# A change to a kernel

A Trainium2 kernel in raw Bass. Each change is traced through the code before it is run; then its result is given, and at the end why.

## The inputs

From the reference program:

~~~python
kernel_name = 'mk_conv_seq_d2_conv_nchw256_r4_0afe26'
~~~

The reference program's inputs, by name, type and shape:

~~~text
x: float32 [16, 64, 56, 56]
L0_conv_qkv_w: float32 [192, 64]
L0_conv_qkv_b: float32 [192]
L0_conv_logit_scale: float32 [8]
L0_conv_bias_table: float32 [169, 8]
L0_conv_rel_index: int32 [49, 49]
L0_conv_proj_w: float32 [64, 64]
L0_conv_proj_b: float32 [64]
L0_conv_gn1_w: float32 [64]
L0_conv_gn1_b: float32 [64]
L0_conv_gn2_w: float32 [64]
L0_conv_gn2_b: float32 [64]
L0_conv_mlp_gn_w: float32 [64]
L0_conv_mlp_gn_b: float32 [64]
L0_conv_mlp_w1: float32 [256, 64]
L0_conv_mlp_b1: float32 [256]
L0_conv_mlp_w2: float32 [64, 256]
L0_conv_mlp_b2: float32 [64]
L1_conv_w_qkv: float32 [192, 64]
L1_conv_w_proj: float32 [64, 64]
~~~

## The kernel

This version passes the check below. Parts that the changes do not touch are left out, as marked.

~~~python
import concourse.bass as bass
from concourse import mybir
from contextlib import ExitStack
IMAGES, CH, RES, WIN = 16, 64, 56, 7
TOKENS = RES * RES
NWIN = (RES // WIN) ** 2
WTOK = WIN * WIN
GROUPS = RES // WIN
GTOK = TOKENS // GROUPS
H0, D0 = 8, 8
H1, D1 = 4, 16
HID = 256
TABLE = (2 * WIN - 1) ** 2
TILES = -(-TOKENS // 128)
PADTOK = TILES * 128
PAIR = 2 * GTOK
PIECES = 6
STACK = PIECES * D1
SHIFT = 3
EXP_UNITS = TILES * 2
STAGES = 2 * H1
HALF = TOKENS // 2
PV_LAG = 2
STAGE_TILES = ((0, -(-TILES // 2)), (-(-TILES // 2), TILES))
MAX_LEAD, MAX_RATE = 120, 2.04
SHIFT_LAG = 4
def maxima_schedule():
    slots, due = [], None
    for stage in range(STAGES):
        count = 0
        for tile in range(*STAGE_TILES[stage % 2]):
            for chunk in range(GROUPS):
                slots.append((stage, tile, chunk))
                count += 1
                if stage > 0 and count == SHIFT_LAG:
                    slots.append((stage - 1, None, None))
    slots.append((STAGES - 1, None, None))
    return slots
MAXIMA = maxima_schedule()
FINAL_UNITS = [(STAGES - 1) * EXP_UNITS + 34 + 3 * i for i in range(4)]
RING = len(MAXIMA)
def maxima_before(unit):
    return min(RING, MAX_LEAD + int(MAX_RATE * unit))
LN100 = 4.605170185988092
def attention_mlp_kernel(nc, x, qkv0, qkv0_b, logit_scale, table, rel_index, proj0, proj0_b, gn1_w, gn1_b,
                         gn2_w, gn2_b, gnm_w, gnm_b, w1, b1, w2, b2, qkv1, proj1,
                         ident, head_sum, head_spread, group_mean, head_mask, rows, out, scratch_bias, scratch_att, scratch_den,
                         scratch_rden):
    f32, bf16, i32 = mybir.dt.float32, mybir.dt.bfloat16, mybir.dt.int32
    ALU, ACT, AX = mybir.AluOpType, mybir.ActivationFunctionType, mybir.AxisListType
    ctx = ExitStack()
    with ctx:
        def sb(name, shape, dt=f32):
            return ctx.enter_context(nc.sbuf_tensor(name, shape, dt))
        def sem(name):
            return ctx.enter_context(nc.semaphore(name))
# ... lines 57 to 71 left out
        scale_raw, minus_half = vec[:, 15:16], vec[:, 16:17]
        pbias = vec[0:CH, 17:18]
        idf = sb("idf", [128, 128])
        idb = sb("idb", [128, 128], bf16)
        hsum = sb("hsum", [128, 32])
        spread = sb("spread", [128, 4, 128])
        gmean = sb("gmean", [CH, CH])
        vmask = sb("vmask", [2 * WTOK, 2 * D0])
        tab = sb("tab", [128, 2, H0])
        bias = sb("bias", [128, H0 * WTOK])
        x_in = sb("x_in", [CH, TOKENS])
        x_w = sb("x_w", [CH, PADTOK])
        T2 = sb("T2", [128, TOKENS])
        T3 = sb("T3", [128, TOKENS])
        T4 = sb("T4", [128, PADTOK])
        z_w = sb("z_w", [CH, PADTOK])
        kmask = sb("kmask", [CH, 2, H0, GTOK])
        SP_ = sb("SPx", [128, 4, PAIR])
        PV_ = sb("PVx", [128, 2, 4, 512])
        VB = sb("VB", [2 * WTOK, 2, 8, 4, 32])
        piece_l = sb("piece_l", [128, TOKENS], bf16)
        pieces = [T2[:, :].bitcast(bf16)[:, 0:TOKENS], T2[:, :].bitcast(bf16)[:, TOKENS:2 * TOKENS], piece_l[:, :]]
        QS = sb("QS", [128, H1, PADTOK], bf16)
        KS = sb("KS", [128, H1, PADTOK], bf16)
        small = sb("small", [128, 256])
        nmt = sb("nmt", [3 * TILES, 128], bf16)
        nmp = sb("nmp", [128, 3 * TILES], bf16)
        o_st = T4[:, 4 * GTOK:6 * GTOK].rearrange("p (a n) -> p a n", a=2)
        Sb = SP_[:, :, :].rearrange("p a n -> p (a n)").rearrange("p (b c n) -> p b c n", b=2, c=4)
        Sb = SP_[:, :, :].rearrange("p (b c) n -> p b (c n)", b=2)
        hid = SP_[:, :, :]
        E = SP_[:, :, :]
        PT = PV_
# ... lines 105 to 112 left out
        nmx, den, rden = small[:, 0:32], small[:, 32:64], small[:, 64:96]
# ... lines 114 to 120 left out
        PS = ctx.enter_context(nc.psum_tensor("PS", [128, 8, 512], f32))
        s_w, s_k = sem("weights_loaded"), sem("scale_loaded")
        s_i0, s_i1, s_i2, s_i3, s_i4, s_i5, s_i6 = (sem(f"setup{i}") for i in range(7))
        s_bd, s_bl = sem("bias_stored"), sem("bias_loaded")
        s_setup = sem("setup_chain")
        s_xin, s_xw, s_x2 = sem("x_loaded"), sem("x_by_windows"), sem("x_twice")
        s_qk, s_sq, s_ssq, s_max, s_root, s_rn, s_xp, s_qn = (sem(n) for n in (
            "qk_product", "qk_squares", "head_sums", "sums_bounded", "norms", "norms_inverted", "norms_spread",
            "qk_normalised"))
        s_km = [sem("kmask_even"), sem("kmask_odd")]
        s_S, s_add, s_sub, s_exp0, s_P, s_V, s_vb = (sem(n) for n in (
            "win_scores", "win_biased", "win_shifted", "win_exps", "win_probs", "win_v", "win_v_blocks"))
        s_T, s_PT, s_PV, s_at, s_pr, s_h1 = (sem(n) for n in (
            "win_transposed", "win_transposed_copied", "win_pv", "win_att", "win_proj", "residual1"))
        s_gq, s_gr, s_pq, s_pw, s_af = (sem(n) for n in (
            "gn_request", "gn_mean", "pow_request", "pow_done", "gn_affine"))
        s_h, s_mi, s_m1, s_hid, s_m2, s_h2, s_z = (sem(n) for n in (
            "h_ready", "mlp_in", "mlp1", "hidden", "mlp2", "residual2", "z_ready"))
        s_gqk, s_ph, s_r, s_pm, s_pl, s_gv, s_va, s_ones = (sem(n) for n in (
            "gqk", "piece_h", "rest", "piece_m", "piece_l", "gv", "v_all_ready", "ones_set"))
        s_st = [sem(f"stacks_loaded{h}") for h in range(H1)]
# ... lines 142 to 145 left out
        s_al, s_dl, s_dr, s_ds, s_rl, s_ao, s_fp, s_fin, s_out = (sem(n) for n in (
            "att_loaded", "den_loaded", "den_inverted", "rden_stored", "rden_loaded", "att_scaled",
            "final_proj", "final", "out_written"))
        s_out = [s_out, sem("out_written2")]
        s_cd, s_ch, s_cf = sem("dve_chain"), sem("dve_head_chain"), sem("dve_final_chain")
        CD = 60
        def wait_apart(eng, semaphore, value):
            value = eng.to_reg(value)
            eng.wait_ge(s_i1, 9)
            eng.wait_ge(semaphore, value)
        block = ctx.enter_context(nc.Block())
        NLOAD = 33
        @block.sync
        def _(sp):
            def load(dst, src, s=s_w):
                sp.dma_start(dst, src).then_inc(s, 16)
            col = lambda v: v.rearrange("(n o) -> n o", o=1)
            load(T3[:, 0:WTOK * WTOK].bitcast(i32), rel_index.rearrange("n m -> (n m)").partition_broadcast(128))
            load(tab[:, 0, :], table[0:128, :])
            load(tab[0:TABLE - 128, 1, :], table[128:TABLE, :])
            load(rows_c, rows)
            load(w_qk0[:], qkv0[:, 0:128])
            load(w_v0[:], qkv0[:, 128:192])
            sp.wait_ge(s_i0, 2)
            for p in range(4):
                load(w_p0[32 * p:32 * p + 16, :], proj0[16 * p:16 * p + 16, :])
            load(w_p0c[:], proj0)
            load(w_1[:], w1)
            load(w_2[:], w2.rearrange("(a p) c -> p a c", a=2))
            load(w_qk1[:], qkv1[:, 0:128])
            load(w_v1[:], qkv1[:, 128:192])
            load(w_p1[:], proj1)
            load(bqk0, col(qkv0_b[0:128]))
# ... lines 179 to 188 left out
            load(spread[:], head_spread)
            load(gmean[:], group_mean)
            load(vmask[:], head_mask)
            for h in range(H0):
                load(scale_raw[CH + D0 * h:CH + D0 * h + D0, :],
                     logit_scale[h:h + 1].partition_broadcast(D0), s_k)
            sp.wait_ge(s_i4, 7)
            sp.dma_start(scratch_bias, T4[0:H0, 0:WTOK * WTOK]).then_inc(s_bd, 16)
            sp.wait_ge(s_bd, 16)
            sp.wait_ge(s_i0, 2)
            for q in range(2):
                sp.dma_start(bias[64 * q:64 * q + WTOK, :].rearrange("n (h m) -> n h m", h=H0),
                             scratch_bias.rearrange("h (n m) -> n h m", n=WTOK)).then_inc((s_bl, s_out[1])[q], 16)
            sp.dma_start(x_in[:], x[0, :, :]).then_inc(s_xin, 16)
            def load_k(t, g):
                sp.wait_ge(s_qn, t * 4 + g // 2 + 1)
                for h in range(H0):
                    sp.dma_start(kmask[D0 * h:D0 * h + D0, g % 2, h, :],
                                 T4[CH + D0 * h:CH + D0 * h + D0, g * GTOK:(g + 1) * GTOK])\
                      .then_inc(s_km[g % 2], 16)
            load_k(0, 0)
            load_k(0, 1)
            with sp.Fori(0, IMAGES) as b:
                sp.wait_ge(s_xw, b * 8 + 8)
                sp.dma_start(x_in[:], x[bass.ds((b + 1) % IMAGES, 1), :, :].rearrange("o c n -> (o c) n"))\
                  .then_inc(s_xin, 16)
                for g in range(2, GROUPS):
                    sp.wait_ge(s_S, b * 8 + g - 1)
                    load_k(b, g)
                sp.wait_ge(s_pl, b * 4 + 4)
                sp.wait_ge(s_pm, b * 4 + 4)
                for h in range(H1):
                    for dst, base, order in ((QS, 0, (0, 0, 1, 1, 0, 2)), (KS, CH, (0, 1, 0, 1, 2, 0))):
                        for j, pc in enumerate(order):
                            sp.dma_start(dst[D1 * j:D1 * j + D1, h, 0:TOKENS],
                                         pieces[pc][base + D1 * h:base + D1 * h + D1, :]).then_inc(s_st[h], 16)
                def shift_rows(stage):
                    t0, t1 = STAGE_TILES[stage % 2]
                    sp.wait_ge(s_mu, b * RING + MAXIMA.index((stage, None, None)) + 1)
                    for pc in range(3):
                        sp.dma_start(QS[STACK + pc:STACK + pc + 1, stage // 2, t0 * 128:t1 * 128]
                                     .rearrange("p (t n) -> p t n", n=128),
                                     nmt[(t1 - t0) * pc:(t1 - t0) * (pc + 1), :]).then_inc(s_sh, 16)
                def store_half(stage):
                    h, half = stage // 2, stage % 2
                    sp.wait_ge(s_o, b * STAGES + stage + 1)
                    for j in range(4):
                        sl = slice(j * GTOK, (j + 1) * GTOK)
                        sp.dma_start(scratch_att[half, h * D1:(h + 1) * D1, sl],
                                     o_st[32 * j:32 * j + D1, half, :]).then_inc(s_od, 16)
                        sp.dma_start(scratch_den[half, h:h + 1, sl],
                                     o_st[32 * j + D1:32 * j + D1 + 1, half, :]).then_inc(s_od, 16)
                    wait_apart(sp, s_od, (b * STAGES + stage + 1) * 128)
                def invert_sums(half):
                    sp.dma_start(dcomp, scratch_den[half, :, :].rearrange("h (a n) -> (h a) n", a=32))\
                      .then_inc(s_dl, 16)
                    sp.dma_start(att[half], scratch_att[half, :, :]).then_inc(s_al, 16)
                    sp.wait_ge(s_dr, b * 2 + half + 1)
                    sp.dma_start(scratch_rden[half, :, :].rearrange("h (a n) -> (h a) n", a=32), rdcomp)\
                      .then_inc(s_ds, 16)
                    sp.wait_ge(s_ds, b * 32 + half * 16 + 16)
                    for h in range(H1):
                        sp.dma_start(inv_sums[half][D1 * h:D1 * h + D1, :],
                                     scratch_rden[half, h, :].partition_broadcast(D1)).then_inc(s_rl, 16)
                def write_out(half):
                    sp.wait_ge(s_fin, b * 8 + 4 * half + 5)
                    sp.dma_start(out[bass.ds(b, 1), :, half * HALF:(half + 1) * HALF]
                                 .rearrange("o c n -> (o c) n"), result[half]).then_inc(s_out[half], 16)
                shift_rows(0)
                for stage in range(STAGES):
                    if stage + 1 < STAGES:
                        shift_rows(stage + 1)
                    store_half(stage)
                    if stage == STAGES - 2:
                        invert_sums(0)
                        write_out(0)
                invert_sums(1)
                load_k(b + 1, 0)
                write_out(1)
                load_k(b + 1, 1)
            sp.wait_ge(s_out[0], 16 * IMAGES)
            sp.wait_ge(s_out[1], 16 * IMAGES + 16)
            for i in range(2):
                sp.wait_ge(s_km[i], 512 * IMAGES + 128)
        @block.gpsimd
        def _(pl):
            nc.gpsimd.memset(w_p0[:], 0.0).then_inc(s_i0, 1)
            nc.gpsimd.memset(bias[:], 0.0).then_inc(s_i0, 1)
            nc.gpsimd.memset(x_w[:], 0.0).then_inc(s_i1, 1)
            nc.gpsimd.memset(kmask[:], 0.0).then_inc(s_i1, 1)
            nc.gpsimd.memset(VB[:], 0.0).then_inc(s_i1, 1)
            nc.gpsimd.memset(z_w[:, TOKENS:PADTOK], 0.0).then_inc(s_i1, 1)
            nc.gpsimd.memset(T4[:, TOKENS:PADTOK], 0.0).then_inc(s_i1, 1)
            nc.gpsimd.memset(QS[:], 0.0).then_inc(s_i1, 1)
            nc.gpsimd.memset(KS[:], 0.0).then_inc(s_i1, 1)
            pl.wait_ge(s_i1, 7)
            nc.gpsimd.memset(KS[STACK:STACK + SHIFT, :, 0:TOKENS], 1.0).then_inc(s_i1, 1)
            pl.wait_ge(s_i1, 8)
            nc.gpsimd.memset(minus_half, -0.5).then_inc(s_i1, 1)
            def reorder(n):
                for g in range(GROUPS):
                    src = x_in[:, g * GTOK:(g + 1) * GTOK].rearrange("c (i w j) -> c w i j", i=WIN, j=WIN)
                    dst = x_w[:, g * GTOK:(g + 1) * GTOK].rearrange("c (w i j) -> c w i j", i=WIN, j=WIN)
                    nc.gpsimd.tensor_copy(dst, src).then_inc(s_xw, 1)
            pl.wait_ge(s_xin, 16)
            reorder(0)
            with pl.Fori(0, IMAGES) as b:
                wait_apart(pl, s_xw, b * 8 + 8)
                for g in range(GROUPS):
                    if g >= 2:
                        wait_apart(pl, s_V, b * 8 + g - 1)
                    src = x_w[:, g * GTOK:(g + 1) * GTOK].rearrange("c (w m) -> c w m", m=WTOK)
                    nc.gpsimd.tensor_copy(x_tw[:, g % 2, :, :, :], src.unsqueeze(2).broadcast_to([CH, 8, 2, WTOK]))\
                      .then_inc(s_x2, 1)
                for i in range(3):
                    pl.wait_ge(s_pq, b * 3 + i + 1)
                    nc.gpsimd.tensor_tensor(gp[:, 0:1], gt[:, 0:1], minus_half[0:CH, :], ALU.pow).then_inc(s_pw, 1)
                wait_apart(pl, s_PV, b * 8 + 8)
                nc.gpsimd.memset(v_all[:, :, :, D1:32], 1.0).then_inc(s_ones, 1)
                wait_apart(pl, s_ones, b * 2 + 1)
                nc.gpsimd.memset(v_all[TOKENS % 128:128, :, TILES - 1, D1:32], 0.0).then_inc(s_ones, 1)
                pl.wait_ge(s_xin, b * 16 + 32)
                wait_apart(pl, s_h1, b * 8 + 8)
                reorder(b + 1)
        @block.scalar
        def _(act):
            def pair(t, c):
                return t[:, c * PAIR:(c + 1) * PAIR].rearrange("p (a n) -> p a n", a=2)
# ... lines 317 to 319 left out
            def square_qk(t):
                for c in range(4):
                    act.wait_ge(s_qk, t * 4 + c + 1)
                    src = PS[:, 2 * (c % 2):2 * (c % 2) + 2, 0:GTOK]
                    nc.scalar.activation(pair(T2, c), src, ACT.Identity, bias=bqk0).then_inc(s_sq, 1)
                    nc.scalar.activation(pair(T3, c), src, ACT.Square, bias=bqk0).then_inc(s_sq, 1)
                for r in range(2):
                    act.wait_ge(s_max, t * 2 + r + 1)
                    sl = slice(r * GTOK, (r + 1) * GTOK)
                    nc.scalar.activation(T3[:, sl], T3[:, sl], ACT.Sqrt).then_inc(s_root, 1)
            square_qk(0)
            with act.Fori(0, IMAGES) as b:
                act.wait_ge(s_out[1], b * 16 + 16)
                for g in range(GROUPS + 1):
                    if g >= 1:
# ... lines 335 to 347 left out
                for src, dst, fn, s, i in ((T3, T3, ACT.Relu, s_h, 0), (T3, T2, ACT.Identity, s_mi, 1)):
                    act.wait_ge(s_af, b * 3 + i + 1)
                    for a in range(2):
                        nc.scalar.activation(dst[0:CH, a * HALF:(a + 1) * HALF], src[0:CH, a * HALF:(a + 1) * HALF],
                                             fn, bias=gB[:, 0:1], scale=gA[:, 0:1]).then_inc(s, 1)
                for c in range(GROUPS):
                    act.wait_ge(s_m1, b * 8 + c + 1)
                    if c >= 2:
                        act.wait_ge(s_m2, b * 8 + c - 1)
                    for e in range(2):
                        nc.scalar.activation(hid[:, 2 * (c % 2) + e, 0:GTOK], PS[:, 2 * (c % 2) + e, 0:GTOK],
                                             ACT.Relu, bias=b1c[e]).then_inc(s_hid, 1)
                act.wait_ge(s_af, b * 3 + 3)
                for a in range(2):
                    nc.scalar.activation(z_w[:, a * HALF:(a + 1) * HALF], T3[0:CH, a * HALF:(a + 1) * HALF],
                                         ACT.Relu, bias=gB[:, 0:1], scale=gA[:, 0:1]).then_inc(s_z, 1)
                for c in range(5):
                    if c < 4:
# ... lines 366 to 371 left out
                for u in range(STAGES * EXP_UNITS):
                    act.wait_ge(s_gs, b * STAGES * EXP_UNITS + u + 1)
                    if u >= 4:
                        act.wait_ge(s_gpv, b * STAGES * EXP_UNITS + u - 3)
                    nc.scalar.activation(E[:, u % 4, :].rearrange("p (a n) -> p a n", a=2),
                                         PS[:, 2 * (u % 2):2 * (u % 2) + 2, 0:GTOK], ACT.Exp,
                                         scale=D1 ** -0.5).then_inc(s_ex, 1)
                act.wait_ge(s_out[0], b * 16 + 16)
                act.wait_ge(s_ao, b * 4 + 2)
                square_qk(b + 1)
        @block.vector
        def _(dve):
            def pair(t, c):
                return t[:, c * PAIR:(c + 1) * PAIR].rearrange("p (a n) -> p a n", a=2)
            dve.wait_ge(s_w, 16 * NLOAD)
            dve.wait_ge(s_k, 16 * H0)
            nc.vector.tensor_scalar(scale_raw[CH:128, :], scale_raw[CH:128, :], LN100, None, ALU.min).then_inc(s_i5, 1)
            nc.vector.memset(qkscale[0:CH, :], 1.0).then_inc(s_setup, 1)
# ... lines 390 to 394 left out
            NB = WTOK * WTOK // 7
            for c in range(7):
                dve.wait_ge(s_i3, c + 1)
                nc.vector.tensor_copy(T4[0:H0, c * NB:(c + 1) * NB], PS[0:H0, c, 0:NB]).then_inc(s_i4, 1)
            dve.wait_ge(s_i3, 8)
            nc.vector.tensor_tensor(pbias, PS[0:CH, 7, 0:1], pb0, ALU.add).then_inc(s_fin, 1)
            dve.wait_ge(s_setup, 2)
            dve.wait_ge(s_fin, 1)
            dve.wait_ge(s_i6, 1)
            dve.wait_ge(s_i1, 9)
            dve.wait_ge(s_bl, 16)
            dve.wait_ge(s_out[1], 16)
            def bound_sums(t):
                for r in range(2):
                    dve.wait_ge(s_ssq, t * 2 + r + 1)
                    nc.vector.tensor_scalar(T3[:, r * GTOK:(r + 1) * GTOK], PS[:, (4, 0)[r], 0:GTOK], 1e-24, None, ALU.max)\
                      .then_inc(s_max, 1)
            def invert_norms(t):
                for r in range(2):
                    sl = slice(r * GTOK, (r + 1) * GTOK)
                    dve.wait_ge(s_root, t * 2 + r + 1)
                    nc.vector.reciprocal(T3[:, sl], T3[:, sl]).then_inc(s_rn, 1)
            def normalise_qk(t, c0, c1):
                for c in range(c0, c1):
                    dve.wait_ge(s_xp, t * 4 + c + 1)
                    bank = 2 * ((c + 1) % 2)
                    nc.vector.scalar_tensor_tensor(out=pair(T4, c), in0=pair(T2, c), scalar=qkscale,
                                                   in1=PS[:, bank:bank + 2, 0:GTOK],
                                                   op0=ALU.mult, op1=ALU.mult).then_inc(s_qn, 1)
            bound_sums(0)
            invert_norms(0)
            normalise_qk(0, 0, 4)
            with dve.Fori(0, IMAGES) as b:
                n = [0]
                def link(ins):
                    n[0] += 1
                    ins.then_inc(s_cd, 1)
                    dve.wait_ge(s_cd, b * CD + n[0])
                def shift(g):
                    S = Sb[:, g % 2, :]
                    S3 = S.rearrange("p (a m) -> p a m", m=WTOK)
                    dve.wait_ge(s_S, b * 8 + g + 1)
                    if g >= 2:
                        dve.wait_ge(s_T, b * 16 + 2 * (g - 1))
                    nc.vector.tensor_tensor(S.rearrange("p (a n) -> p a n", a=4), PS[:, 0:4, 0:GTOK],
                                            bias[:].unsqueeze(1).broadcast_to([128, 4, GTOK]), ALU.add)\
                      .then_inc(s_add, 1)
                    dve.wait_ge(s_add, b * 8 + g + 1)
                    link(nc.vector.tensor_reduce(nmx, S3, op=ALU.max, axis=AX.X, negate=True))
                    nc.vector.tensor_tensor(S3, S3, nmx.unsqueeze(2).broadcast_to([128, 32, WTOK]), ALU.add)\
                      .then_inc(s_sub, 1)
                def v_blocks(g):
                    dve.wait_ge(s_V, b * 8 + g + 1)
                    if g >= 2:
                        dve.wait_ge(s_PV, b * 8 + g - 1)
                    nc.vector.tensor_tensor(VB[:, g % 2, :, :, 0:2 * D0].rearrange("p w q c -> p (w q) c"),
                                            PS[0:2 * WTOK, 6, :].rearrange("p (a c) -> p a c", c=2 * D0),
                                            vmask[:].unsqueeze(1).broadcast_to([2 * WTOK, 32, 2 * D0]), ALU.mult)\
                      .then_inc(s_vb, 1)
                def normalise(g):
                    S3 = Sb[:, g % 2, :].rearrange("p (a m) -> p a m", m=WTOK)
                    dve.wait_ge(s_exp0, b * 8 + g + 1)
                    link(nc.vector.reduce_sum(den, S3, axis=AX.X))
                    link(nc.vector.reciprocal(rden, den))
                    nc.vector.tensor_tensor(S3, S3, rden.unsqueeze(2).broadcast_to([128, 32, WTOK]), ALU.mult)\
                      .then_inc(s_P, 1)
                def residual(g):
                    sl = slice(g * GTOK, (g + 1) * GTOK)
                    dve.wait_ge(s_pr, b * 8 + g + 1)
                    nc.vector.scalar_tensor_tensor(out=T3[0:CH, sl], in0=PS[0:CH, 7, 0:GTOK], scalar=pbias,
                                                   in1=x_w[:, sl], op0=ALU.add, op1=ALU.add).then_inc(s_h1, 1)
                def chunk_stats(g):
                    n[0] += 1
                    nc.vector.bn_stats(stats[:, g, :], T3[0:CH, g * GTOK:(g + 1) * GTOK]).then_inc(s_cd, 1)
# ... lines 469 to 480 left out
                def group_norm(i):
# ... lines 482 to 487 left out
                    nc.vector.scalar_tensor_tensor(out=ge[:, 0:1], in0=gd[:, 0:1], scalar=gd[:, 0:1],
                                                   in1=mv[:, 1:2], op0=ALU.mult, op1=ALU.add).then_inc(s_gq, 1)
                    dve.wait_ge(s_gr, b * 6 + 2 * i + 2)
                    nc.vector.tensor_scalar(gt[:, 0:1], PS[0:CH, 6, 0:1], 1e-5, None, ALU.add).then_inc(s_pq, 1)
                    dve.wait_ge(s_pw, b * 3 + i + 1)
                    link(nc.vector.tensor_tensor(gA[:, 0:1], gp[:, 0:1], gn_w[i], ALU.mult))
# ... lines 494 to 526 left out
                def take_maxima(r0, r1):
                    for r in range(r0, r1):
                        stage, tile, chunk = MAXIMA[r]
                        t0, t1 = STAGE_TILES[stage % 2]
                        dve.wait_ge(s_mx, b * RING + r + 1)
                        if tile is None:
                            if stage > 0:
                                dve.wait_ge(s_sh, (b * STAGES + stage) * 48)
                            nc.vector.tensor_copy(nmt[0:3 * (t1 - t0), :],
                                                  PS[0:3 * (t1 - t0), 5 + r % 3, 0:64].bitcast(bf16)).then_inc(s_mu, 1)
                            continue
                        n_ = tile * GROUPS + chunk
                        nc.vector.reduce_max(mxp[:, n_:n_ + 1], PS[:, 5 + r % 3, 0:GTOK], axis=AX.X).then_inc(s_mu, 1)
                        if (tile, chunk) == (t1 - 1, GROUPS - 1):
                            dve.wait_ge(s_mu, b * RING + r + 1)
                            shift_pieces(stage)
                def shift_pieces(stage):
# ... lines 544 to 546 left out
                    def step(ins):
                        m[0] += 1
                        ins.then_inc(s_ch, 1)
                        dve.wait_ge(s_ch, (b * STAGES + stage) * 5 + m[0])
                    step(nc.vector.tensor_reduce(nm[:, t0:t1], mxp[:, t0 * GROUPS:t1 * GROUPS]
                                                 .rearrange("p (t q) -> p t q", q=GROUPS), op=ALU.max,
# ... lines 553 to 558 left out
                def copy_half(stage):
                    dve.wait_ge(s_gpv, (b * STAGES + stage + 1) * EXP_UNITS)
                    if stage == 0:
                        for k in range(H1):
                            dve.wait_ge(s_st[k], b * 192 + 192)
                    if stage >= 2:
                        dve.wait_ge(s_od, (b * STAGES + stage - 1) * 128)
                    nc.vector.tensor_copy(o_st[:, stage % 2, :], PS[:, 4, 0:GTOK]).then_inc(s_o, 1)
                def invert_sums(half):
                    dve.wait_ge(s_dl, b * 32 + half * 16 + 16)
                    nc.vector.reciprocal(rdcomp, dcomp).then_inc(s_dr, 1)
                def scale_att(half):
                    dve.wait_ge(s_al, b * 32 + half * 16 + 16)
                    dve.wait_ge(s_rl, b * 128 + half * 64 + 64)
                    for c in range(2):
                        sl = slice(c * PAIR, (c + 1) * PAIR)
                        nc.vector.tensor_tensor(att[half][:, sl], att[half][:, sl], inv_sums[half][:, sl], ALU.mult)\
                          .then_inc(s_ao, 1)
                def add_residual(half):
                    for j in range(4):
                        g = 4 * half + j
                        dve.wait_ge(s_fp, b * 8 + g + 1)
                        nc.vector.tensor_tensor(
                            result[half][:, j * GTOK:(j + 1) * GTOK].rearrange("c (i w j) -> c w i j", i=WIN, j=WIN),
                            PS[0:CH, 5 + g % 3, 0:GTOK].rearrange("c (w i j) -> c w i j", i=WIN, j=WIN),
                            z_w[:, g * GTOK:(g + 1) * GTOK].rearrange("c (w i j) -> c w i j", i=WIN, j=WIN),
                            ALU.add).then_inc(s_fin, 1)
                taken = 0
                for stage in range(STAGES):
                    until = maxima_before((stage + 1) * EXP_UNITS + PV_LAG)
                    take_maxima(taken, until)
                    taken = until
                    copy_half(stage)
                    if stage == STAGES - 2:
                        invert_sums(0)
                        scale_att(0)
                        add_residual(0)
                bound_sums(b + 1)
                invert_norms(b + 1)
                invert_sums(1)
                dve.wait_ge(s_od, (b + 1) * STAGES * 128)
                normalise_qk(b + 1, 0, 4)
                scale_att(1)
                add_residual(1)
        @block.tensor
        def _(pe):
            mm = nc.tensor.matmul
# ... lines 606 to 608 left out
            NB = WTOK * WTOK // 7
            for c in range(7):
                sl = slice(c * NB, (c + 1) * NB)
                mm(PS[0:H0, c, 0:NB], tab[:, 0, :], hot[0][:, sl], start=True, stop=False)
                mm(PS[0:H0, c, 0:NB], tab[0:TABLE - 128, 1, :], hot[1][0:TABLE - 128, sl], start=False, stop=True)\
                    .then_inc(s_i3, 1)
            mm(PS[0:CH, 7, 0:1], w_p0c[:], bv0, start=True, stop=True).then_inc(s_i3, 1)
            pe.wait_ge(s_setup, 2)
            pe.wait_ge(s_i4, 7)
            pe.wait_ge(s_i1, 9)
            def product_qk(t):
                for c in range(4):
                    pe.wait_ge(s_xw, t * 8 + 2 * c + 2)
                    if c >= 2:
                        pe.wait_ge(s_sq, t * 8 + 2 * c - 2)
                    for i in range(2):
                        g = 2 * c + i
                        last = mm(PS[:, g % 4, 0:GTOK], w_qk0[:], x_w[:, g * GTOK:(g + 1) * GTOK],
                                  start=True, stop=True)
                    last.then_inc(s_qk, 1)
            def sum_heads(t):
                for r in range(2):
                    pe.wait_ge(s_sq, t * 8 + 4 * r + 4)
                    for j in range(4):
                        g = 4 * r + j
                        last = mm(PS[32 * j:32 * j + 32, (4, 0)[r], 0:GTOK], hsum[:], T3[:, g * GTOK:(g + 1) * GTOK],
                                  start=True, stop=True)
                    last.then_inc(s_ssq, 1)
            def spread_norms(t):
                for c in range(4):
                    pe.wait_ge(s_rn, t * 2 + c // 2 + 1)
                    if c == 1:
                        pe.wait_ge(s_max, t * 2 + 2)
                    if c >= 2:
                        pe.wait_ge(s_qn, t * 4 + c - 1)
                    for i in range(2):
                        g = 2 * c + i
                        last = mm(PS[:, (g + 2) % 4, 0:GTOK], spread[:, g % 4, :],
                                  T3[:, (g // 4) * GTOK:(g // 4 + 1) * GTOK], start=True, stop=True)
                    last.then_inc(s_xp, 1)
            pe.wait_ge(s_fin, 1)
            product_qk(0)
            sum_heads(0)
            spread_norms(0)
            with pe.Fori(0, IMAGES) as b:
                pe.wait_ge(s_fin, b * 8 + 1)
                def scores(g):
                    pe.wait_ge(s_km[g % 2], b * 512 + (g // 2 + 1) * 128)
                    if g == 0:
                        wait_apart(pe, s_qn, b * 4 + 4)
                    else:
                        wait_apart(pe, s_add, b * 8 + g)
                    for w in range(8):
                        q0 = g * GTOK + w * WTOK
                        last = mm(PS[64 * (w % 2):64 * (w % 2) + 64, w // 2, 0:GTOK], T4[0:CH, q0:q0 + 64],
                                  kmask[:, g % 2, :, w * WTOK:(w + 1) * WTOK], start=True, stop=True)
                    last.then_inc(s_S, 1)
                def values(g):
                    if g >= 1:
                        pe.wait_ge(s_vb, b * 8 + g)
                    pe.wait_ge(s_x2, b * 8 + g + 1)
                    for w in range(8):
                        last = mm(PS[0:2 * WTOK, 6, w * CH:(w + 1) * CH],
                                  x_tw[:, g % 2, w, :, :].rearrange("c a m -> c (a m)"), w_v0[:],
                                  start=True, stop=True)
                    last.then_inc(s_V, 1)
                def transpose(g, half):
                    pe.wait_ge(s_P, b * 8 + g + 1)
                    if 2 * g + half >= 1:
                        pe.wait_ge(s_PT, b * 16 + 2 * g + half)
                    for p in range(2):
                        for q in range(4):
                            c0 = (2 * half + p) * GTOK + q * 2 * WTOK
                            last = nc.tensor.transpose(PS[0:2 * WTOK, 4 + p, q * 128:(q + 1) * 128],
                                                       Sb[:, g % 2, c0:c0 + 2 * WTOK], idf[:])
                    last.then_inc(s_T, 1)
                def attend(g):
                    pe.wait_ge(s_vb, b * 8 + g + 1)
                    if g >= 1:
                        pe.wait_ge(s_h1, b * 8 + g)
                    for w in range(8):
                        if w % 4 == 0:
                            pe.wait_ge(s_PT, b * 16 + 2 * g + w // 4 + 1)
                        for q in range(4):
                            c0 = q * 128 + 64 * (w % 2)
                            last = mm(PS[32 * q:32 * q + 32, 7, w * WTOK:(w + 1) * WTOK], VB[:, g % 2, w, q, :],
                                      PT[0:2 * WTOK, g % 2, w // 2, c0:c0 + WTOK], start=True, stop=True)
                    last.then_inc(s_PV, 1)
                def project(g):
                    pe.wait_ge(s_at, b * 8 + g + 1)
                    mm(PS[0:CH, 7, 0:GTOK], w_p0[:], T2[:, g * GTOK:(g + 1) * GTOK], start=True, stop=True)\
                        .then_inc(s_pr, 1)
# ... lines 701 to 712 left out
                def group_mean_of(i):
                    wait_apart(pe, s_gq, b * 6 + 2 * i + 1)
                    mm(PS[0:CH, 6, 0:1], gmean[:], mv[:, 0:1], start=True, stop=True).then_inc(s_gr, 1)
                    wait_apart(pe, s_gq, b * 6 + 2 * i + 2)
                    mm(PS[0:CH, 6, 0:1], gmean[:], ge[:, 0:1], start=True, stop=True).then_inc(s_gr, 1)
                group_mean_of(0)
                group_mean_of(1)
# ... lines 720 to 767 left out
                def project_att(g):
                    if g >= 3:
                        pe.wait_ge(s_fin, b * 8 + g - 1)
                    wait_apart(pe, s_ao, b * 4 + g // 2 + 1)
                    mm(PS[0:CH, 5 + g % 3, 0:GTOK], w_p1[:], att[g // 4][:, (g % 4) * GTOK:(g % 4 + 1) * GTOK],
                       start=True, stop=True).then_inc(s_fp, 1)
                pe.wait_ge(s_r, b * 4 + 4)
                pe.wait_ge(s_va, b * 2 + 2)
# ... lines 776 to 778 left out
                for u in range(STAGES * EXP_UNITS + PV_LAG):
                    until = maxima_before(u + 1)
                    if u < STAGES * EXP_UNITS:
                        stage, kt, i = u // EXP_UNITS, (u % EXP_UNITS) // 2, u % 2
                        h, half = stage // 2, stage % 2
                        if kt == 0 and i == 0:
                            pe.wait_ge(s_sh, (b * STAGES + stage) * 48 + 48)
                        if u >= 2:
                            pe.wait_ge(s_ex, b * STAGES * EXP_UNITS + u - 1)
                        for j in range(2):
                            c = 4 * half + 2 * i + j
                            last = mm(PS[:, 2 * (u % 2) + j, 0:GTOK],
                                      KS[0:STACK + SHIFT, h, kt * 128:(kt + 1) * 128],
                                      QS[0:STACK + SHIFT, h, c * GTOK:(c + 1) * GTOK], start=True, stop=True)
                        last.then_inc(s_gs, 1)
                    maxima(done, max(done, until - 1))
                    if u >= PV_LAG:
                        k = u - PV_LAG
                        stage, kt, i = k // EXP_UNITS, (k % EXP_UNITS) // 2, k % 2
                        pe.wait_ge(s_ex, b * STAGES * EXP_UNITS + k + 1)
                        if k % EXP_UNITS == 0 and stage > 0:
                            pe.wait_ge(s_o, b * STAGES + stage)
                        for j in range(2):
                            q0 = 32 * (2 * i + j)
                            last = mm(PS[q0:q0 + 32, 4, 0:GTOK], v_all[:, stage // 2, kt, :],
                                      E[:, k % 4, j * GTOK:(j + 1) * GTOK], start=(kt == 0), stop=(kt == TILES - 1))
                        last.then_inc(s_gpv, 1)
                    maxima(max(done, until - 1), until)
                    done = until
                    if u in FINAL_UNITS:
                        project_att(FINAL_UNITS.index(u))
                product_qk(b + 1)
                pe.wait_ge(s_o, (b + 1) * STAGES)
                sum_heads(b + 1)
                spread_norms(b + 1)
                for g in range(4, GROUPS):
                    project_att(g)
def constants():
    import numpy as np
    head = np.arange(128) // D0
    group = np.arange(CH) // 4
    mask = np.repeat(np.arange(2), WTOK)[:, None] == np.repeat(np.arange(2), D0)[None, :]
    return {
        "ident": np.eye(128, dtype=np.float32),
        "head_sum": (head[:, None] == np.arange(32)[None, :]).astype(np.float32),
        "head_spread": (np.arange(128)[:, None, None] == 32 * np.arange(4)[None, :, None]
                        + head[None, None, :]).astype(np.float32),
        "group_mean": (group[:, None] == group[None, :]).astype(np.float32) / 4,
        "head_mask": mask.astype(np.float32),
        "rows": np.stack([np.arange(128), np.arange(128) + 128], 1).astype(np.float32),
    }
_ORDER = ["x", "qkv_w", "qkv_b", "logit_scale", "bias_table", "rel_index", "proj_w", "proj_b", "gn1_w", "gn1_b",
          "gn2_w", "gn2_b", "mlp_gn_w", "mlp_gn_b", "mlp_w1", "mlp_b1", "mlp_w2", "mlp_b2"]
_TRANSPOSED = {"qkv_w", "proj_w", "mlp_w1", "mlp_w2"}
def kernel(**inputs):
    import numpy as np
    import concourse.bacc as bacc
    from concourse.bass_utils import run_bass_kernel_spmd as run
    given = {"x": np.asarray(inputs["x"]).reshape(IMAGES, CH, TOKENS)}
# ... lines 838 to 845 left out
    for name, a in given.items():
        a = np.ascontiguousarray(a)
        arrays["in_" + name] = a
        args.append(nc.dram_tensor("in_" + name, a.shape, mybir.dt.from_np(a.dtype), kind="ExternalInput").ap())
    f32 = mybir.dt.float32
    args.append(nc.dram_tensor("out_0", [IMAGES, CH, TOKENS], f32, kind="ExternalOutput").ap())
    for name, shape in (("scratch_bias", [H0, WTOK * WTOK]), ("scratch_att", [2, CH, HALF]),
                        ("scratch_den", [2, H1, HALF]), ("scratch_rden", [2, H1, HALF])):
        args.append(nc.dram_tensor(name, shape, f32, kind="Internal").ap())
# ... lines 855 to 859 left out
~~~

## The check

Each version is built for the chip and then run in the instruction-level simulator with its race detector on. The run must end, and the outputs must be finite and agree with the reference within bounds. A version can fail by a data race, a semaphore race, a deadlock, NaN or inf, wrong values, a read of memory that it has not written, or a refusal by the build. The simulator fills memory that was never written with NaN and refuses most reads of bytes that still belong to an earlier tile.

## Change 1, to the kernel above

~~~diff
--- before.py
+++ after.py
@@ -20,10 +20,11 @@
 EXP_UNITS = TILES * 2
 STAGES = 2 * H1
 HALF = TOKENS // 2
+EARLY = 2
 PV_LAG = 2
 STAGE_TILES = ((0, -(-TILES // 2)), (-(-TILES // 2), TILES))
 MAX_LEAD, MAX_RATE = 120, 2.04
-SHIFT_LAG = 4
+SHIFT_LAG = 6
 def maxima_schedule():
     slots, due = [], None
     for stage in range(STAGES):
@@ -44,7 +45,8 @@
 LN100 = 4.605170185988092
 def attention_mlp_kernel(nc, x, qkv0, qkv0_b, logit_scale, table, rel_index, proj0, proj0_b, gn1_w, gn1_b,
                          gn2_w, gn2_b, gnm_w, gnm_b, w1, b1, w2, b2, qkv1, proj1,
-                         ident, head_sum, head_spread, group_mean, head_mask, rows, out, scratch_bias, scratch_att, scratch_den,
+                         ident, head_sum, head_spread, group_mean, head_mask, query_ident, rows,
+                         out, scratch_bias, scratch_att, scratch_den,
                          scratch_rden):
     f32, bf16, i32 = mybir.dt.float32, mybir.dt.bfloat16, mybir.dt.int32
     ALU, ACT, AX = mybir.AluOpType, mybir.ActivationFunctionType, mybir.AxisListType
@@ -78,14 +80,13 @@
         gmean = sb("gmean", [CH, CH])
         vmask = sb("vmask", [2 * WTOK, 2 * D0])
         tab = sb("tab", [128, 2, H0])
-        bias = sb("bias", [128, H0 * WTOK])
         x_in = sb("x_in", [CH, TOKENS])
         x_w = sb("x_w", [CH, PADTOK])
         T2 = sb("T2", [128, TOKENS])
         T3 = sb("T3", [128, TOKENS])
         T4 = sb("T4", [128, PADTOK])
         z_w = sb("z_w", [CH, PADTOK])
-        kmask = sb("kmask", [CH, 2, H0, GTOK])
+        kmask = sb("kmask", [128, 2, H0, GTOK])
         SP_ = sb("SPx", [128, 4, PAIR])
         PV_ = sb("PVx", [128, 2, 4, 512])
         VB = sb("VB", [2 * WTOK, 2, 8, 4, 32])
@@ -128,8 +129,9 @@
             "qk_product", "qk_squares", "head_sums", "sums_bounded", "norms", "norms_inverted", "norms_spread",
             "qk_normalised"))
         s_km = [sem("kmask_even"), sem("kmask_odd")]
-        s_S, s_add, s_sub, s_exp0, s_P, s_V, s_vb = (sem(n) for n in (
-            "win_scores", "win_biased", "win_shifted", "win_exps", "win_probs", "win_v", "win_v_blocks"))
+        s_id = [sem("queries_even"), sem("queries_odd")]
+        s_S, s_sub, s_exp0, s_P, s_V, s_vb = (sem(n) for n in (
+            "win_scores", "win_shifted", "win_exps", "win_probs", "win_v", "win_v_blocks"))
         s_T, s_PT, s_PV, s_at, s_pr, s_h1 = (sem(n) for n in (
             "win_transposed", "win_transposed_copied", "win_pv", "win_att", "win_proj", "residual1"))
         s_gq, s_gr, s_pq, s_pw, s_af = (sem(n) for n in (
@@ -166,7 +168,7 @@
             load(rows_c, rows)
             load(w_qk0[:], qkv0[:, 0:128])
             load(w_v0[:], qkv0[:, 128:192])
-            sp.wait_ge(s_i0, 2)
+            sp.wait_ge(s_i0, 1)
             for p in range(4):
                 load(w_p0[32 * p:32 * p + 16, :], proj0[16 * p:16 * p + 16, :])
             load(w_p0c[:], proj0)
@@ -195,10 +197,12 @@
             sp.wait_ge(s_i4, 7)
             sp.dma_start(scratch_bias, T4[0:H0, 0:WTOK * WTOK]).then_inc(s_bd, 16)
             sp.wait_ge(s_bd, 16)
-            sp.wait_ge(s_i0, 2)
-            for q in range(2):
-                sp.dma_start(bias[64 * q:64 * q + WTOK, :].rearrange("n (h m) -> n h m", h=H0),
-                             scratch_bias.rearrange("h (n m) -> n h m", n=WTOK)).then_inc((s_bl, s_out[1])[q], 16)
+            sp.wait_ge(s_i1, 9)
+            for slot in range(2):
+                for w in range(8):
+                    sp.dma_start(kmask[CH:CH + WTOK, slot, :, w * WTOK:(w + 1) * WTOK],
+                                 scratch_bias.rearrange("h (n m) -> n h m", n=WTOK))\
+                      .then_inc(s_out[1] if (slot, w) == (1, 7) else s_bl, 16)
             sp.dma_start(x_in[:], x[0, :, :]).then_inc(s_xin, 16)
             def load_k(t, g):
                 sp.wait_ge(s_qn, t * 4 + g // 2 + 1)
@@ -206,8 +210,12 @@
                     sp.dma_start(kmask[D0 * h:D0 * h + D0, g % 2, h, :],
                                  T4[CH + D0 * h:CH + D0 * h + D0, g * GTOK:(g + 1) * GTOK])\
                       .then_inc(s_km[g % 2], 16)
-            load_k(0, 0)
-            load_k(0, 1)
+            def set_queries(t, g):
+                sp.wait_ge(s_km[g % 2], t * 512 + (g // 2 + 1) * 128)
+                sp.dma_start(T4[CH:CH + WTOK, g * GTOK:(g + 1) * GTOK], query_ident).then_inc(s_id[g % 2], 16)
+            for g in range(2):
+                load_k(0, g)
+                set_queries(0, g)
             with sp.Fori(0, IMAGES) as b:
                 sp.wait_ge(s_xw, b * 8 + 8)
                 sp.dma_start(x_in[:], x[bass.ds((b + 1) % IMAGES, 1), :, :].rearrange("o c n -> (o c) n"))\
@@ -215,6 +223,7 @@
                 for g in range(2, GROUPS):
                     sp.wait_ge(s_S, b * 8 + g - 1)
                     load_k(b, g)
+                    set_queries(b, g)
                 sp.wait_ge(s_pl, b * 4 + 4)
                 sp.wait_ge(s_pm, b * 4 + 4)
                 for h in range(H1):
@@ -264,16 +273,17 @@
                         write_out(0)
                 invert_sums(1)
                 load_k(b + 1, 0)
+                set_queries(b + 1, 0)
                 write_out(1)
                 load_k(b + 1, 1)
+                set_queries(b + 1, 1)
             sp.wait_ge(s_out[0], 16 * IMAGES)
             sp.wait_ge(s_out[1], 16 * IMAGES + 16)
             for i in range(2):
-                sp.wait_ge(s_km[i], 512 * IMAGES + 128)
+                sp.wait_ge(s_id[i], 64 * IMAGES + 16)
         @block.gpsimd
         def _(pl):
             nc.gpsimd.memset(w_p0[:], 0.0).then_inc(s_i0, 1)
-            nc.gpsimd.memset(bias[:], 0.0).then_inc(s_i0, 1)
             nc.gpsimd.memset(x_w[:], 0.0).then_inc(s_i1, 1)
             nc.gpsimd.memset(kmask[:], 0.0).then_inc(s_i1, 1)
             nc.gpsimd.memset(VB[:], 0.0).then_inc(s_i1, 1)
@@ -402,7 +412,7 @@
             dve.wait_ge(s_fin, 1)
             dve.wait_ge(s_i6, 1)
             dve.wait_ge(s_i1, 9)
-            dve.wait_ge(s_bl, 16)
+            dve.wait_ge(s_bd, 16)
             dve.wait_ge(s_out[1], 16)
             def bound_sums(t):
                 for r in range(2):
@@ -431,17 +441,14 @@
                     ins.then_inc(s_cd, 1)
                     dve.wait_ge(s_cd, b * CD + n[0])
                 def shift(g):
-                    S = Sb[:, g % 2, :]
-                    S3 = S.rearrange("p (a m) -> p a m", m=WTOK)
+                    scores = PS[:, 0:4, 0:GTOK].rearrange("p a (h m) -> p a h m", m=WTOK)
+                    nmx4 = nmx.rearrange("p (a h) -> p a h", a=4)
                     dve.wait_ge(s_S, b * 8 + g + 1)
+                    link(nc.vector.tensor_reduce(nmx4, scores, op=ALU.max, axis=AX.X, negate=True))
                     if g >= 2:
                         dve.wait_ge(s_T, b * 16 + 2 * (g - 1))
-                    nc.vector.tensor_tensor(S.rearrange("p (a n) -> p a n", a=4), PS[:, 0:4, 0:GTOK],
-                                            bias[:].unsqueeze(1).broadcast_to([128, 4, GTOK]), ALU.add)\
-                      .then_inc(s_add, 1)
-                    dve.wait_ge(s_add, b * 8 + g + 1)
-                    link(nc.vector.tensor_reduce(nmx, S3, op=ALU.max, axis=AX.X, negate=True))
-                    nc.vector.tensor_tensor(S3, S3, nmx.unsqueeze(2).broadcast_to([128, 32, WTOK]), ALU.add)\
+                    nc.vector.tensor_tensor(Sb[:, g % 2, :].rearrange("p (a h m) -> p a h m", a=4, m=WTOK), scores,
+                                            nmx4.unsqueeze(3).broadcast_to([128, 4, H0, WTOK]), ALU.add)\
                       .then_inc(s_sub, 1)
                 def v_blocks(g):
                     dve.wait_ge(s_V, b * 8 + g + 1)
@@ -585,7 +592,7 @@
                             ALU.add).then_inc(s_fin, 1)
                 taken = 0
                 for stage in range(STAGES):
-                    until = maxima_before((stage + 1) * EXP_UNITS + PV_LAG)
+                    until = maxima_before((stage + 1) * EXP_UNITS + PV_LAG) - EARLY * (stage < STAGES - 2)
                     take_maxima(taken, until)
                     taken = until
                     copy_half(stage)
@@ -593,6 +600,7 @@
                         invert_sums(0)
                         scale_att(0)
                         add_residual(0)
+                take_maxima(taken, RING)
                 bound_sums(b + 1)
                 invert_norms(b + 1)
                 invert_sums(1)
@@ -647,21 +655,23 @@
                                   T3[:, (g // 4) * GTOK:(g // 4 + 1) * GTOK], start=True, stop=True)
                     last.then_inc(s_xp, 1)
             pe.wait_ge(s_fin, 1)
+            pe.wait_ge(s_bl, 240)
+            pe.wait_ge(s_out[1], 16)
             product_qk(0)
             sum_heads(0)
             spread_norms(0)
             with pe.Fori(0, IMAGES) as b:
                 pe.wait_ge(s_fin, b * 8 + 1)
                 def scores(g):
-                    pe.wait_ge(s_km[g % 2], b * 512 + (g // 2 + 1) * 128)
+                    pe.wait_ge(s_id[g % 2], b * 64 + (g // 2 + 1) * 16)
                     if g == 0:
                         wait_apart(pe, s_qn, b * 4 + 4)
                     else:
-                        wait_apart(pe, s_add, b * 8 + g)
+                        wait_apart(pe, s_sub, b * 8 + g)
                     for w in range(8):
-                        q0 = g * GTOK + w * WTOK
-                        last = mm(PS[64 * (w % 2):64 * (w % 2) + 64, w // 2, 0:GTOK], T4[0:CH, q0:q0 + 64],
-                                  kmask[:, g % 2, :, w * WTOK:(w + 1) * WTOK], start=True, stop=True)
+                        q0, m = g * GTOK + w * WTOK, (64, WTOK)[w == 7]
+                        last = mm(PS[64 * (w % 2):64 * (w % 2) + m, w // 2, 0:GTOK], T4[0:CH + WTOK, q0:q0 + m],
+                                  kmask[0:CH + WTOK, g % 2, :, w * WTOK:(w + 1) * WTOK], start=True, stop=True)
                     last.then_inc(s_S, 1)
                 def values(g):
                     if g >= 1:
@@ -825,6 +835,7 @@
                         + head[None, None, :]).astype(np.float32),
         "group_mean": (group[:, None] == group[None, :]).astype(np.float32) / 4,
         "head_mask": mask.astype(np.float32),
+        "query_ident": np.tile(np.eye(WTOK, dtype=np.float32), (1, RES // WIN)),
         "rows": np.stack([np.arange(128), np.arange(128) + 128], 1).astype(np.float32),
     }
 _ORDER = ["x", "qkv_w", "qkv_b", "logit_scale", "bias_table", "rel_index", "proj_w", "proj_b", "gn1_w", "gn1_b",
~~~

### Trace

1. The hunks in order.
 - Constants: `EARLY = 2` is new, `SHIFT_LAG` goes from 4 to 6 and moves shift slots in `MAXIMA`.
 - Signature: adds `query_ident`.
 - Buffers: `bias` goes, `kmask` becomes 128 partitions with the same bytes each.
 - Semaphores: `s_id` pair added, `s_add` removed.
 - SP: `s_i0` wait 2 to 1; 16 bias DMAs into `kmask[64:113]`; `set_queries` writes `T4[64:113]`; end waits on `s_id`.
 - Pool: `bias` memset gone.
 - DVE: `s_bl` wait becomes `s_bd`; `shift` reads PS banks 0-3 twice; `EARLY` shortens `take_maxima`; a trailing `take_maxima` is added.
 - PE: waits `s_bl` 240 and `s_out[1]` 16; `scores` contracts 113 rows, with `m` 49 at w=7.
 - Constants: `query_ident`, `[49, 392]`.

2. Is the arithmetic the same? `kmask[64+n, slot, h, w*49+m]` receives `scratch_bias[h, n*49+m]`. `T4[64+n, g*392+w*49+i]` is 1 only for n=i. The contraction adds bias[h,i,m] to the q.k sum, as the old add did, before the maximum. `np.tile(eye(49),(1,8))` is [49,392], matching the `T4` slice. The dict position between `head_mask` and `rows` matches the signature; the argument assembly in `kernel` is partly left out.

3. Who initialises `kmask[64:113]`? Pool memsets all 128 partitions under `s_i1`. SP now waits `s_i1` 9, and the nine increments are seven memsets plus two later ones, so the zero cannot land on the bias. The source `scratch_bias` is waited by `s_bd` 16. There are 16 DMAs: 15 on `s_bl` give 240 and (1,7) goes to `s_out[1]`. PE waits the full total of both, so no partial count passes. `load_k` touches rows 0..63 only, so the bias rows persist for all images.

4. What did the old waits guard? DVE's `s_bl` wait implied that the scratch store had finished reading `T4[0:8]` before `normalise_qk` overwrote it. `s_bd` 16 says exactly that. `s_i0` now has one increment, from the `w_p0` memset, and the visible waiter asks for 1.

5. Does `set_queries` overwrite K too soon? For g=0, t=0 it waits `s_km[0]` 128, which is eight DMAs of 16. For g=2 it waits 256, for g=6 512, and for image 1, g=0, 640. Each parity adds 512 per image. Same-parity loads are separated by this very wait, so the total means that the reads of `T4` for this g are finished. The DVE write of those columns precedes, by `s_qn` in `load_k`.

6. Does PE read the columns while they change? At w=7 the old slice of 64 ran from g*392+343 to g*392+407, into the next group, which SP may now be writing. The new `m` of 49 ends at g*392+392. At w=6 the slice ends at 294+64=358, inside the group. `scores(g)` waits `s_id` 16, 32, 48, 64 in an image, plus 64 per image. The next same-parity DMA is issued only after `s_S` shows `scores(g-2)` finished. The end wait 64*16+16=1040 matches 64 slots plus the tail one.

7. With `m`=49, bank 3 partitions 113..127 are not written by `scores`, yet DVE reads all 128. Is that unwritten memory? `product_qk` writes full 128 partitions of banks 0-3, and `spread_norms` writes `(g+2)%4`, which is bank 3 for g=1 and 5, with M=128. So finite inverse norms, or later full-width data, are there. The PSUM page of the Trainium skill says `first_mm` clears bits and not data, and VectorE reads them. The row maximum is subtracted, so exp stays in 0..1 with a sum of at least 1. `attend` takes only `c0:c0+49` of each 64, so these rows are dropped. Nothing non-finite enters the transposes.

8. Are the operands of `shift` legal? The reduce reads [128,4,8,49] from PSUM and writes [128,4,8] to SBUF. The add has one PSUM tensor and one SBUF tensor, with three free dims; `add_residual` already uses three free dims with a PSUM operand. The output is fp32 in SBUF.

9. `nmx` ordering: the reduce of g overwrites what the add of g-1 reads. `s_S` g+1 comes from `scores(g)`, which waited `s_sub` g, so that add is complete. `link` keeps one increment per `shift`, as before, so `b * CD + n` stays aligned. The same `s_sub` wait keeps PE off banks 0-3 until both DVE reads are over. `Sb` is written only after the `s_T` wait for g-2, still ahead of the add. No wait on another engine is added upstream of the release, so PE's dependency on other engines is the same as through `s_add`: `s_T` for g-2 was already ahead of it.

10. Slot schedule: stages have 104 and 96 tile slots, RING = 800+8 = 808. With lag 6 the shift slots are 110, 207, 312, 409, 514, 611, 716, 807. PE needs slot k issued by u=50k: `maxima_before` gives 120 at 0, 222 at 50, 324 at 100, 426 at 150, 528, 630, 732, then 808. All lie beyond the slot. The initial call and the body of `maxima` are partly left out; 110 is below MAX_LEAD 120.

11. Does `EARLY` starve PE? DVE stops at 224, 326, 428, 530, 632, 734, then 808, 808. For stage 0, M=226. Before the last `s_gpv` of the stage, at u=51, PE issues `until-1` slots, up to index 224. With three banks that index needs 221 consumed; DVE has consumed up to 223. The margin holds for every stage through 5, and stages 6 and 7 take everything, so the trailing call is empty. A shift slot r needs the pieces from slot r-7, also already taken.

12. Could the DVE shift slot hang on `s_sh`? Slot k waits for `shift_rows(k-1)`, issued after `store_half(k-3)`. Slot 312 is taken after `copy_half(0)`, and slot 409 before `copy_half(2)`, needing only `copy_half(0)`. Slot 807 is taken before `copy_half(6)`, needing `copy_half(4)`. All precede. `nmt` is not overwritten before its DMA is done.

13. Do bank 5-7 reuses hold? `project_att(0)` waits `s_ao`, which follows the full take at stage 6, so slot 807 has been read. `o_st` lies in `T4` columns 1568..2351; the queries there were consumed by `scores` long before, and `normalise_qk` of the next image waits `s_od`.

14. Weighing: no fault followed from any step. The riskiest access is the `set_queries` write into `T4[64:113]` beside the K reads and PE's neighbouring read; `sp.wait_ge(s_km[g % 2], ...)` and `(64, WTOK)[w == 7]` close it. What stays open is the unseen bodies and the stale rows of bank 3, which look finite. The forecast is a pass.

Verdict before the run: it passes the check (chance of passing: 86 in 100).

### Result

The version passed the check.

## Why change 1 passed

A near version failed with a data race:

~~~text
RaceCondition: Single-core race (core 0)
WRITE(T4) without proper synchronization with prior op READ(T4) which is PE instruction #47, but this WRITE is only synchronized with PE instructions through #33. The current op is SDMA packets on HWDGE queue of SP (qSPDynamicHW) engines 0,1,2,3,4,5,6 (#76 on engine 0).
Prior Instruction I-13845 :  PE Matmult out=[dt.float32@PS_set+263680:[[4096, 64], [1, 392]]] in=[dt.float32@kmask_set+343:[[6272, 113], [392, 8], [1, 49]], dt.float32@T4_set+343:[[3200, 113], [1, 64]]] start_tensor_calc=True stop_tensor_calc=True tile_size=(128, 64) tile_position=(0, 64)  update:S[win_scores]++1
[cut]
~~~

From that version to this one:

~~~diff
--- before.py
+++ after.py
@@ -670,6 +670,6 @@
                         wait_apart(pe, s_sub, b * 8 + g)
                     for w in range(8):
-                        q0 = g * GTOK + w * WTOK
-                        last = mm(PS[64 * (w % 2):64 * (w % 2) + 64, w // 2, 0:GTOK], T4[0:CH + WTOK, q0:q0 + 64],
+                        q0, m = g * GTOK + w * WTOK, (64, WTOK)[w == 7]
+                        last = mm(PS[64 * (w % 2):64 * (w % 2) + m, w // 2, 0:GTOK], T4[0:CH + WTOK, q0:q0 + m],
                                   kmask[0:CH + WTOK, g % 2, :, w * WTOK:(w + 1) * WTOK], start=True, stop=True)
                     last.then_inc(s_S, 1)
~~~

The easiest place to break was the last window of a group. `set_queries` is a new SP write into `T4[CH:CH + WTOK, ...]`, and `scores` now contracts those rows too. At w == 7 a 64-column slice of group 0 covers columns 343 to 406, but group 0 ends at 391. The other 15 columns belong to group 1. `scores(0)` waits for `s_id[0]` and `s_qn` but not for `s_id[1]`, and `set_queries(0, 1)` has no wait on `s_S`, so nothing orders that read with the write.

The line `q0, m = g * GTOK + w * WTOK, (64, WTOK)[w == 7]` ends the slice at column 391. At w == 6 the slice ends at 357, inside the group.

The near version's message names this read: `T4_set+343:[[3200, 113], [1, 64]]`, with kmask offset 343. It gives the write only as a DMA on the SP queue, on engines 0 to 6. That is likely `set_queries` for group 1: by the DMA page's rule 49 rows give k = 7, while an 8-row `load_k` would give 8. The deciding rule, from the message, is that a DMA's write must be synchronised with a prior PE read of the same bytes. The narrower slice leaves bank 3 partitions 113 to 127 with older finite values, and `c0:c0 + WTOK` drops them later. Chip behaviour: not run.

The trace in hindsight. The forecast was right. Step 6 decided it: it found the old slice running to g*392+407, into a group that SP may be writing, and closed it with `m` of 49. One sentence there is too wide: "The next same-parity DMA is issued only after `s_S` shows `scores(g-2)` finished". For groups 0 and 1 of the next image the guard is `sp.wait_ge(s_qn, ...)` in `load_k`. The sentence in step 11 that a shift slot r needs the pieces from slot r-7 is false for the last one: slot 807 needs those of slot 806, which DVE takes just before it. The slot indices 110 to 807 and the DVE stops 224 to 734, then 808 twice, recount correctly. The result settles the doubt about the stale rows of bank 3 in the simulator. Steps 2, 10 and 11 touched the left-out `kernel` and `maxima` lines; the pass speaks for them in the simulator only.

To carry over. When new rows of a buffer are filled per group by a DMA, check that each padded matmul slice, above all the last window's, stays inside the group whose semaphore the reader waited for.
